# A change to a kernel

A Trainium2 kernel in Tile for eight cores. Each change is traced through the code before it is run; then its result is given, and at the end why.

## The inputs

From the reference program:

~~~python
kernel_name = 'mk_conv_seq_d2_conv_nchw64_dc40f8'
~~~

The reference program's inputs, by name, type and shape, before any split over the cores:

~~~text
x: bfloat16 [4, 64, 80, 80]
L0_conv_mask: bfloat16 [1, 1, 80, 80]
L1_conv_mask: bfloat16 [1, 1, 80, 80]
~~~

## The kernel

This version passes the check below.

~~~python
import numpy as np
import ml_dtypes
import concourse.bass as bass
import concourse.tile as tile
from concourse import mybir
from concourse.libnrt import PhysicalAddress, get_dma_mask_from_physical, logical_to_physical_core_id
from concourse.kernels.custom_comms.operand import DstId, remote_transfer
BF = mybir.dt.bfloat16
F32 = mybir.dt.float32
ACTF = mybir.ActivationFunctionType
ALU = mybir.AluOpType
AX = mybir.AxisListType
ET = mybir.EngineType
PSUM = bass.MemoryType.PSUM
W = 41
M0 = 42
FL = 1888
NT = 13
SC = 10.0
ESC = 1e-4
GRP = [list(range(8))]
CH = [(0, 4), (4, 7), (7, 10), (10, 13)]
XO = M0 + 42
def input_shard_spec():
    return {"x": ("core_a", None, None, None)}
def _tables():
    offs = [dy * W + dx for dy in (-1, 0, 1) for dx in (-1, 0, 1)]
    band = np.zeros((3, 128, 128), np.float32)
    for k in (-1, 0, 1):
        for m in range(128):
            for d in offs:
                r = m + d - 128 * k
                if 0 <= r < 128:
                    band[k + 1, r, m] = 1.0
    valid = np.zeros((128, 14), np.float32)
    for t in range(14):
        for p in range(128):
            y, x = divmod(128 * t + p, W)
            valid[p, t] = 0.0 if (y < 40 and x < 40) else -30000.0
    flags = np.ones((8, 128, 1), np.float32)
    flags[3::4, 70:] = 0.0
    return band, valid, flags
def _route(arm, peers, per):
    ps = arm.pa.phys
    base = arm.logical - arm.logical % 8
    taken, res = 0, []
    for r in peers:
        pd = logical_to_physical_core_id(base + r, arm.node_id_4, trn_type="TRN2")
        free = get_dma_mask_from_physical(ps, pd) & ~taken
        mine = [e for e in range(16) if free >> e & 1][:per]
        assert len(mine) == per, (ps, pd, per)
        m = sum(1 << e for e in mine)
        taken |= m
        res.append((PhysicalAddress.from_phys(pd), m))
    return res
def _engines(arm, src, dst):
    base = arm.logical - arm.logical % 8
    a = logical_to_physical_core_id(base + src, arm.node_id_4, trn_type="TRN2")
    b = logical_to_physical_core_id(base + dst, arm.node_id_4, trn_type="TRN2")
    return bin(get_dma_mask_from_physical(a, b)).count("1")
def kernel(tc, ins, outs):
    nc = tc.nc
    x = ins["x"]
    out = outs[0]
    band_np, valid_np, flags_np = _tables()
    d_id = nc.inline_tensor(np.eye(128).astype(ml_dtypes.bfloat16))
    d_cst = nc.inline_tensor(np.concatenate([valid_np, band_np[0], band_np[1], band_np[2]], axis=1).astype(np.float32))
    d_flag = nc.inline_tensor(flags_np.reshape(8 * 128, 1))
    pid = nc.partition_id()
    q = pid % 4
    with tc.tile_pool(name="const", bufs=1) as cp, \
         tc.tile_pool(name="img", bufs=1) as ip, \
         tc.tile_pool(name="small", bufs=2) as sp, \
         tc.tile_pool(name="pg", bufs=3, space=PSUM) as pg, \
         tc.tile_pool(name="po", bufs=1, space=PSUM) as po, \
         tc.tile_pool(name="pm", bufs=2, space=PSUM) as pm, \
         tc.manual_schedule():
        def rows41(ap, r0, n):
            return ap[:, M0 + W * r0: M0 + W * (r0 + n)].rearrange("p (a b) -> p a b", b=W)
        XX = ip.tile([128, 2, 40, 80], BF, name="XX")
        nc.sync.dma_start(XX[0:64, 0, 0:20], x[0, :, 0:40:2, :])
        nc.scalar.dma_start(XX[0:64, 0, 20:40], x[0, :, 40:80:2, :])
        nc.scalar.preload_act_table_set("natural_log_exp_and_others")
        identB = cp.tile([128, 128], BF, name="identB")
        nc.gpsimd.dma_start(identB[:], d_id[:, :])
        C = cp.tile([128, 398], F32, name="C")
        nc.gpsimd.dma_start(C[:], d_cst[:, :])
        flag = cp.tile([128, 1], F32, name="flag")
        nc.gpsimd.dma_start(flag[:], d_flag[bass.ds(pid * 128, 128), :])
        vbias = C[:, 0:14]
        bandF = [C[:, 14 + 128 * k:142 + 128 * k] for k in range(3)]
        PBs = [[ip.tile([128, FL], BF, name=f"PB{b}{v}") for v in range(2)] for b in range(2)]
        FFs = [ip.tile([128, 4, FL], BF, name=f"FF{b}") for b in range(2)]
        bTs = [ip.tile([128, 14, 2, 128], BF, name=f"bT{b}") for b in range(2)]
        As = [ip.tile([128, 13, 12, 42], BF, name=f"A{b}") for b in range(2)]
        Bs = [ip.tile([128, 14, 462], BF, name=f"B{b}") for b in range(2)]
        Ds = [ip.tile([128, 14, 462], BF, name=f"D{b}") for b in range(2)]
        Rs = [ip.tile([128, 11, 42], BF, name=f"R{b}") for b in range(2)]
        PLs = [ip.tile([128, 2, 451], BF, name=f"PL{b}") for b in range(2)]
        def zero_pb(e, b, v):
            P_ = PBs[b][v]
            e.memset(P_[:, 0:M0 + W], 0.0)
            e.memset(P_[:, M0 + 40 * W:FL], 0.0)
            c = 40 if v == 1 else 0
            e.memset(rows41(P_[:], 1, 39)[:, :, c:c + 1], 0.0)
        def zero_ff(e, b):
            e.memset(FFs[b][64:128, 0, FL - 1:FL], 0.0)
            e.memset(FFs[b][64:128, 1, FL - 41:FL], 0.0)
        zero_pb(nc.vector, 0, 1)
        zero_ff(nc.vector, 0)
        ones32 = cp.tile([128, 32], BF, name="ones32")
        nc.vector.memset(ones32[:], 1.0)
        onesb = cp.tile([128, 128], BF, name="onesb")
        nc.vector.memset(onesb[:], 1.0)
        eighth = cp.tile([128, 1], BF, name="eighth")
        nc.vector.memset(eighth[:], 0.125)
        zero_pb(nc.vector, 1, 1)
        zero_ff(nc.vector, 1)
        zero_pb(nc.gpsimd, 0, 0)
        zero_pb(nc.gpsimd, 1, 0)
        def zero_a(b):
            nc.gpsimd.memset(As[b][:, :, 0, :], 0.0)
            nc.gpsimd.memset(As[b][:, :, 1:12, 0:1], 0.0)
            nc.gpsimd.memset(As[b][:, :, 1:12, 41:42], 0.0)
        def zero_n(b):
            nc.gpsimd.memset(Rs[b][:], 0.0)
            nc.gpsimd.memset(Bs[b][0:41, 0, :], 0.0)
            nc.gpsimd.memset(Bs[b][:, 13, :], 0.0)
            nc.gpsimd.memset(Ds[b][0:1, 0, :], 0.0)
            nc.gpsimd.memset(PLs[b][:], 0.0)
        def dei(eng, b, v, h, r0, n):
            P_ = PBs[b][v]
            eng(rows41(P_[64 * h:64 * h + 64], r0 + h, n)[:, :, (1 - v):(1 - v) + 40], XX[64 * h:64 * h + 64, b, r0:r0 + n, (1 - v):80:2])
        xs = [None, None]
        Zps = [None, None]
        def PF(b, dq):
            FF, PB, bT = FFs[b], PBs[b], bTs[b]
            f = PB[1][0:64]
            dq.dma_start(FF[64:128, 0, 0:FL - 1], PB[1][0:64, 1:FL])
            dq.dma_start(FF[64:128, 1, 0:FL - W], PB[1][0:64, W:FL])
            dq.dma_start(FF[0:64, 2, bass.ds(q * 410 + XO, 451)], PB[1][0:64, bass.ds(q * 410 + XO, 451)])
            nc.gpsimd.tensor_copy(FF[0:64, 1], f)
            C2 = sp.tile([128, 16], F32, name="C2")
            nc.vector.memset(C2[:], 0.0)
            sq = sp.tile([128, 14, 64], F32, name="sq")
            pts = []
            for h in range(2):
                pt = pm.tile([128, 8, 128], BF, name="pt", tag="pm")
                pts.append(pt)
                lo, hi = 7 * h, 7 * h + 7
                for t in range(lo, hi):
                    nc.tensor.transpose(pt[:, t - lo, 0:64], PB[1][0:64, M0 + 128 * t:M0 + 128 * t + 128], identB[0:64, 0:64])
                nc.scalar.activation(sq[:, lo:hi], pt[:, 0:7, 0:64], ACTF.Square)
                if h == 1:
                    nc.vector.tensor_copy(FF[0:64, 0], f)
                yield
            for h in range(2):
                lo, hi = 7 * h, 7 * h + 7
                nc.vector.reduce_sum(C2[:, 1 + lo:1 + hi], sq[:, lo:hi], axis=AX.X)
                nc.scalar.copy(bT[:, lo:hi, 1, 0:64], pts[h][:, 0:7, 0:64])
                yield
            pn = pm.tile([128, 512], F32, name="pn", tag="pm")
            for k in range(3):
                nc.tensor.matmul(pn[:, 0:14], bandF[k], C2[:, k:k + 14], start=(k == 0), stop=(k == 2))
            yield
            n2 = sp.tile([128, 14], F32, name="n2")
            nc.vector.tensor_scalar(n2[:], pn[:, 0:14], ESC * ESC, None, op0=ALU.max)
            y0 = sp.tile([128, 14], F32, name="y0")
            nc.scalar.activation(y0[:], n2[:], ACTF.Ln)
            nc.scalar.activation(y0[:], y0[:], ACTF.Exp, scale=-0.5)
            nc.scalar.copy(FF[0:64, 3], f)
            yield
            ta = sp.tile([128, 14], F32, name="ta")
            nc.vector.scalar_tensor_tensor(ta[:], n2[:], -0.5, y0[:], op0=ALU.mult, op1=ALU.mult)
            nc.vector.tensor_tensor(ta[:], ta[:], y0[:], op=ALU.mult)
            nc.vector.scalar_tensor_tensor(y0[:], ta[:], 1.5, y0[:], op0=ALU.add, op1=ALU.mult)
            xn = sp.tile([128, 14], F32, name="xn")
            nc.vector.tensor_tensor(xn[:], n2[:], y0[:], op=ALU.mult)
            sl = sp.tile([128, 14], F32, name="sl")
            xhl = sp.tile([128, 4, 14], BF, name="xhl")
            nc.vector.tensor_copy(xhl[:, 0], xn[:])
            nc.vector.tensor_copy(xhl[:, 2:4], xn[:].unsqueeze(1).broadcast_to([128, 2, 14]))
            nc.vector.tensor_tensor(xhl[:, 1], xn[:], xhl[:, 0], op=ALU.subtract)
            nc.vector.tensor_scalar(sl[:], y0[:], SC, None, op0=ALU.mult)
            xs[b] = sl
            yield
            xp = pm.tile([56, 1024], BF, name="xp", tag="pm")
            nc.tensor.transpose(xp[:, 0:128], xhl[:].rearrange("p a b -> p (a b)"), identB[:])
            xr = sp.tile([56, 2, 128], BF, name="xr")
            nc.vector.tensor_scalar(xr[:, 1, :], xp[:, 0:128], -1.0, None, op0=ALU.mult)
            nc.vector.tensor_copy(xr[:, 0, :], xp[:, 0:128])
            dq.dma_start(FF[64:67, 3, XO:XO + 1792].rearrange("r (t f) -> r t f", f=128), xr[0:42, 1, :])
            dq.dma_start(FF[64:67, 2, XO:XO + 1792].rearrange("r (t f) -> r t f", f=128), xr[14:56, 0, :])
        def PR(b):
            PB, bT = PBs[b], bTs[b]
            for v in (1, 0):
                p0 = 64 if v else 0
                for h in range(2):
                    pt = pm.tile([128, 8, 128], BF, name="pt", tag="pm")
                    lo, hi = 7 * h, 7 * h + 7
                    for t in range(lo, hi):
                        nc.tensor.transpose(pt[:, t - lo, p0:128], PB[v][p0:128, M0 + 128 * t:M0 + 128 * t + 128], identB[p0:128, p0:128])
                    nc.scalar.copy(bT[:, lo:hi, v, p0:128], pt[:, 0:7, p0:128])
                    yield
        def zsum(b, t0, t1):
            for t in range(t0, t1):
                gq = t % 4
                nc.tensor.matmul(Zps[b][32 * gq:32 * gq + 32, 0:440].rearrange("p (a b) -> p a b", b=40), ones32[:], As[b][:, t, 1:12, 1:41], start=(t < 4), stop=(t >= 9), skip_group_check=True)
        def G(b):
            FF, A = FFs[b], As[b]
            def mv(i, off, K=128):
                a = FF[0:K, i, bass.ds(q * 410 + (M0 + off), 451)]
                return a.rearrange("p (a b) -> p a b", b=W)[:, :, 0:40]
            for t in range(NT):
                P = pg.tile([128, 512], F32, name="P")
                Pv = P[:, 0:440].rearrange("p (a b) -> p a b", b=40)
                for i, dy in enumerate((-1, 0, 1)):
                    off = dy * W - 1
                    nc.tensor.matmul(Pv, FF[:, 0, M0 + 128 * t + off:M0 + 128 * t + off + 128], mv(0, off), start=(i == 0), stop=False)
                yield
                off = -W + 1
                nc.tensor.matmul(Pv, FF[:, 1, M0 + 128 * t + off:M0 + 128 * t + off + 128], mv(1, off), start=False, stop=False)
                nc.tensor.matmul(Pv, FF[0:67, 3, XO + 128 * t:XO + 128 * t + 128], mv(2, 42, 67), start=False, stop=True)
                nc.scalar.activation(A[:, t, 1:12, 1:41], Pv, ACTF.Exp, bias=vbias[:, t:t + 1], scale=xs[b][:, t:t + 1])
                if t == 5:
                    Zps[b] = pg.tile([128, 512], F32, name="Zp", tag="z", bufs=1)
                if t in (5, 9):
                    zsum(b, t - 5, t - 1)
                yield
        def N(b, yq, wq):
            A, B, D, R = As[b], Bs[b], Ds[b], Rs[b]
            zsum(b, 8, 13)
            yield
            Zh = sp.tile([128, 440], BF, name="Zh")
            nc.scalar.copy(Zh[:], Zps[b][:, 0:440])
            yield
            zt = pm.tile([128, 512], F32, name="zt", tag="pm")
            for g in range(4):
                nc.tensor.matmul(zt[0:110, g:g + 1], Zh[:, 110 * g:110 * g + 110], eighth[:], start=True, stop=True)
            rz = sp.tile([110, 4], F32, name="rz")
            nc.vector.tensor_scalar(rz[:], zt[0:110, 0:4], 1e-20, None, op0=ALU.add)
            rc = sp.tile([110, 4], BF, name="rc")
            with nc.allow_low_precision("softmax normaliser in bf16 like the weights"):
                nc.vector.reciprocal(rc[:], rz[:])
            nc.vector.tensor_scalar(rc[:, 3:4], rc[:, 3:4], flag[0:110, 0:1], None, op0=ALU.mult)
            dg = sp.tile([110, 4, 110], BF, name="dg")
            nc.vector.tensor_tensor(dg[:], identB[0:110, 0:110].unsqueeze(1).broadcast_to([110, 4, 110]), rc[:].unsqueeze(2).broadcast_to([110, 4, 110]), op=ALU.mult)
            yield
            Rp = pm.tile([128, 512], F32, name="Rp", tag="pm")
            nc.tensor.matmul(Rp[:, 0:440], onesb[0:110, :], dg[:].rearrange("p a b -> p (a b)"), start=True, stop=True)
            nc.scalar.copy(R[:, :, 1:41], Rp[:, 0:440].rearrange("p (a b) -> p a b", b=40))
            yield
            Af = A[:].rearrange("p t a b -> p t (a b)")
            Rf = R[:].rearrange("p a b -> p (a b)")
            for (t0, t1) in CH:
                nc.vector.tensor_tensor(Af[:, t0:t1, 42:504], Af[:, t0:t1, 42:504], Rf.unsqueeze(1).broadcast_to([128, t1 - t0, 462]), op=ALU.mult)
                nc.sync.dma_start(B[41:128, t0:t1, :], Af[0:87, t0:t1, 0:462])
                yq.dma_start(B[0:41, t0 + 1:t1 + 1, :], Af[87:128, t0:t1, 0:462])
                yield
            for (t0, t1) in CH:
                nc.vector.tensor_tensor(Af[:, t0:t1, 42:504], Af[:, t0:t1, 42:504], B[:, t0:t1, :], op=ALU.add)
                nc.sync.dma_start(D[1:128, t0:t1, 1:462], Af[0:127, t0:t1, 42:503])
                wq.dma_start(D[0:1, t0 + 1:t1 + 1, 1:462], Af[127:128, t0:t1, 42:503])
                if t1 == 13:
                    wq.dma_start(D[1:17, 13, 1:462], B[0:16, 13, 0:461])
                yield
            for (t0, t1) in CH:
                nc.vector.tensor_tensor(Af[:, t0:t1, 43:504], Af[:, t0:t1, 43:504], D[:, t0:t1, 1:462], op=ALU.add)
                if t1 == 13:
                    nc.vector.tensor_tensor(D[0:17, 13, 1:462], D[0:17, 13, 1:462], B[0:17, 13, 1:462], op=ALU.add)
                yield
        def GM(b, O, vs):
            bT, A, D = bTs[b], As[b], Ds[b]
            for t in range(14):
                K = 128 if t < 13 else 17
                T = A[0:K, t, 1:12, :] if t < 13 else D[0:K, 13, :].rearrange("p (a b) -> p a b", b=42)
                for v in vs:
                    nc.tensor.matmul(O[v][:, 0:451].rearrange("p (a b) -> p a b", b=W), bT[0:K, t, v, :], T[:, :, 1:42], start=(t == 0), stop=(t == 13))
                yield
        def newO():
            return [po.tile([128, 512], F32, name=f"O{v}") for v in range(2)]
        def pl_copy(O, PL, v, p0, p1, eng):
            c = 1 - v
            src = O[v][p0:p1, 0:451].rearrange("p (a b) -> p a b", b=W)[:, :, c:c + 40]
            dst = PL[p0:p1, v, :].rearrange("p (a b) -> p a b", b=W)[:, :, c:c + 40]
            if eng is nc.vector:
                eng.tensor_copy(dst, src)
            else:
                eng.copy(dst, src)
        def EX(b):
            PL, PB = PLs[b], PBs[b]
            O = newO()
            with tc.collective(replica_groups=GRP, shared_outs=[PB[0][:], PB[1][:]], sems=3, stream=("x", b)) as cc:
                def send(k, parts):
                    for arm in tc.SwitchCoreId([ET.Pool], n=512):
                        rank = arm.logical % 8
                        g, qq = rank // 4, rank % 4
                        rt = _route(arm, [4 * g + i for i in range(4)] * len(parts), 4 // len(parts))
                        tr = []
                        for i, (v, h) in enumerate(parts):
                            j0 = 1 if (h or qq) else 0
                            j1 = 10 if (qq == 3 and not h) else 11
                            n = W * (j1 - j0)
                            o = M0 + W * (10 * qq + j0)
                            for pa, m in rt[4 * i:4 * i + 4]:
                                tr.append(remote_transfer(dst_ids=[DstId(rid=pa.rid, pnc=pa.pnc)], dma_engine_mask=m, remote_sem=cc.sems[k].sem, src=PL[64 * h:64 * h + 64, v, W * j0:W * j1], dst=PB[v][64 * h:64 * h + 64, o:o + n]))
                        cc.remote_dma_fused(tr)
                    cc.wait_inc(cc.sems[k], 16, acquire=[PB[v][64 * h:64 * h + 64] for v, h in parts])
                yield
                yield from GM(b, O, (1,))
                pl_copy(O, PL, 1, 0, 64, nc.scalar)
                send(0, [(1, 0)])
                yield
                yield from GM(b, O, (0,))
                pl_copy(O, PL, 1, 64, 128, nc.vector)
                pl_copy(O, PL, 0, 0, 128, nc.scalar)
                send(1, [(1, 1)])
                send(2, [(0, 0), (0, 1)])
                yield
        def FIN(b):
            O = newO()
            yield from GM(b, O, (0, 1))
            Y = sp.tile([64, 22, 80], BF, name="Y")
            for v in range(2):
                for h in range(2):
                    src = O[v][64 * h:64 * h + 64, 0:451].rearrange("p (a b) -> p a b", b=W)[:, :, (1 - v):(1 - v) + 40]
                    (nc.scalar.copy if v else nc.vector.tensor_copy)(Y[:, (1 - h):22:2, (1 - v):80:2], src)
            OUT = XX[:].rearrange("p b a c -> p (b a c)")
            with tc.collective(replica_groups=GRP, shared_outs=[XX[:]], sems=1, stream=("f", b)) as cc:
                for arm in tc.SwitchCoreId([ET.Pool], n=512):
                    rank = arm.logical % 8
                    g, qq = rank // 4, rank % 4
                    ((pa, m),) = _route(arm, [0], _engines(arm, rank, 0))
                    lo = 1 if qq == 0 else 2
                    hi = 21 if qq == 3 else 22
                    y0 = 20 * qq - 1 + lo
                    cc.remote_dma_fused([remote_transfer(dst_ids=[DstId(rid=pa.rid, pnc=pa.pnc)], dma_engine_mask=m, remote_sem=cc.sems[0].sem, src=Y[:].rearrange("p a b -> p (a b)")[:, lo * 80:hi * 80], dst=OUT[64 * g:64 * g + 64, y0 * 80:(y0 + hi - lo) * 80])])
                    if rank == 0:
                        cc.wait_inc(cc.sems[0], sum(_engines(arm, r, 0) for r in range(8)), acquire=[XX[:]])
            yield
        def store(b, eng):
            for g in range(2):
                eng.dma_start(out[2 * g + b].rearrange("c a e -> c (a e)"), XX[64 * g:64 * g + 64].rearrange("p b a c -> p (b a c)"))
        def drain(g):
            for _ in g:
                pass
        def step(g, n=1):
            for _ in range(n):
                if next(g, 0) == 0:
                    return
        def weave(main, plan):
            i = 0
            for _ in main:
                for fn in plan.get(i, ()):
                    fn()
                i += 1
            for k in sorted(plan):
                if k >= i:
                    for fn in plan[k]:
                        fn()
        def adv(g, n=1):
            return lambda: step(g, n)
        nc.sync.dma_start(XX[0:64, 1], x[1, :, 0:80:2, :])
        dei(nc.vector.tensor_copy, 0, 1, 0, 0, 20)
        dei(nc.scalar.copy, 0, 1, 0, 20, 20)
        pf0 = PF(0, nc.sync)
        pf1 = PF(1, nc.sync)
        pr0 = PR(0)
        pr1 = PR(1)
        step(pf0, 5)
        dei(nc.vector.tensor_copy, 1, 1, 0, 0, 40)
        step(pf0, 2)
        drain(pf0)
        nc.sync.dma_start(XX[64:128, 0], x[0, :, 1:80:2, :])
        nc.sync.dma_start(XX[64:128, 1], x[1, :, 1:80:2, :])
        zero_a(0)
        step(pf1, 1)
        zero_a(1)
        zero_n(0)
        zero_n(1)
        p = {1: [adv(pf1)], 3: [adv(pf1)], 4: [adv(pf1)],
             5: [lambda: dei(nc.vector.tensor_copy, 0, 1, 1, 0, 40)],
             6: [adv(pf1), lambda: dei(nc.vector.tensor_copy, 0, 0, 0, 0, 40)],
             8: [adv(pf1)], 10: [adv(pf1)], 12: [adv(pf1), lambda: dei(nc.vector.tensor_copy, 0, 0, 1, 0, 40)],
             14: [adv(pr0)], 17: [adv(pr0)], 18: [lambda: dei(nc.vector.tensor_copy, 1, 1, 1, 0, 40)], 20: [adv(pr0)],
             21: [lambda: dei(nc.vector.tensor_copy, 1, 0, 0, 0, 40)], 23: [adv(pr0)], 24: [lambda: dei(nc.vector.tensor_copy, 1, 0, 1, 0, 40)]}
        weave(G(0), p)
        drain(pf1)
        drain(pr0)
        def gplan(n, extra=None):
            p = {2: [adv(n)], 3: [adv(n)], 4: [adv(n)], 6: [adv(n)]}
            for i in range(12):
                p.setdefault(8 + i + i // 3, []).append(adv(n))
            for k, v in (extra or {}).items():
                p.setdefault(k, []).extend(v)
            return p
        n0 = N(0, nc.scalar, nc.gpsimd)
        weave(G(1), gplan(n0, {5: [adv(pr1)], 11: [adv(pr1)], 15: [adv(pr1)], 19: [adv(pr1)]}))
        drain(n0)
        drain(pr1)
        n1 = N(1, nc.scalar, nc.gpsimd)
        pf0 = PF(0, nc.gpsimd)
        ex0 = EX(0)
        step(ex0, 6)
        step(n1)
        step(ex0, 5)
        step(n1)
        step(ex0, 3)
        step(n1)
        step(ex0, 2)
        step(ex0, 4)
        step(n1)
        drain(ex0)
        step(n1)
        step(n1)
        step(pf0)
        step(n1)
        step(pf0)
        step(n1)
        step(pf0, 2)
        step(n1)
        step(pf0)
        step(pf0)
        step(n1)
        step(pf0)
        step(n1)
        drain(pf0)
        step(n1)
        ex1 = EX(1)
        step(n1)
        step(ex1, 5)
        step(n1)
        step(ex1, 3)
        step(n1)
        step(ex1, 3)
        drain(n1)
        drain(ex1)
        pf1 = PF(1, nc.gpsimd)
        pr0 = PR(0)
        pr1 = PR(1)
        weave(G(0), {4: [adv(pf1)], 5: [adv(pf1)], 6: [adv(pf1)], 7: [adv(pf1)], 9: [adv(pf1)], 11: [adv(pf1)], 13: [adv(pf1)], 15: [adv(pf1)],
                     16: [adv(pr0)], 18: [adv(pr0)], 20: [adv(pr0)], 22: [adv(pr0)]})
        drain(pf1)
        drain(pr0)
        n0 = N(0, nc.scalar, nc.gpsimd)
        weave(G(1), gplan(n0, {5: [adv(pr1)], 11: [adv(pr1)], 15: [adv(pr1)], 19: [adv(pr1)]}))
        drain(n0)
        drain(pr1)
        n1 = N(1, nc.scalar, nc.gpsimd)
        f0 = FIN(0)
        step(f0, 3)
        step(n1, 2)
        step(f0, 4)
        step(n1, 2)
        drain(f0)
        step(n1, 6)
        store(0, nc.scalar)
        step(n1, 3)
        f1 = FIN(1)
        step(f1, 4)
        step(n1)
        step(f1, 3)
        step(n1)
        step(f1, 3)
        drain(n1)
        drain(f1)
        store(1, nc.sync)
~~~

## The check

Each version is built for the chip and then run in the instruction-level simulator with its race detector on. The run must end, and the outputs must be finite and agree with the reference within bounds. A version can fail by a data race, a semaphore race, a deadlock, NaN or inf, wrong values, a read of memory that it has not written, or a refusal by the build. The simulator fills memory that was never written with NaN and refuses most reads of bytes that still belong to an earlier tile. Tile gives a tile its slot at its first write; tiles of one tag take their slots in the order in which the code first writes them, while other ready work may be reordered; a deadlock over slots is found when the kernel is built.

## Change 1, to the kernel above

~~~diff
--- before.py
+++ after.py
@@ -19,7 +19,8 @@
 SC = 10.0
 ESC = 1e-4
 GRP = [list(range(8))]
-CH = [(0, 4), (4, 7), (7, 10), (10, 13)]
+CH = [(0, 7), (7, 13)]
+SEG = [(0, 6), (6, 11)]
 XO = M0 + 42
 def input_shard_spec():
     return {"x": ("core_a", None, None, None)}
@@ -38,7 +39,7 @@
             y, x = divmod(128 * t + p, W)
             valid[p, t] = 0.0 if (y < 40 and x < 40) else -30000.0
     flags = np.ones((8, 128, 1), np.float32)
-    flags[3::4, 70:] = 0.0
+    flags[3::4, 60:] = 0.0
     return band, valid, flags
 def _route(arm, peers, per):
     ps = arm.pa.phys
@@ -202,18 +203,22 @@
                         nc.tensor.transpose(pt[:, t - lo, p0:128], PB[v][p0:128, M0 + 128 * t:M0 + 128 * t + 128], identB[p0:128, p0:128])
                     nc.scalar.copy(bT[:, lo:hi, v, p0:128], pt[:, 0:7, p0:128])
                     yield
-        def zsum(b, t0, t1):
+        def zsum(b, s_, t0, t1):
+            r0, r1 = SEG[s_]
+            n = 40 * (r1 - r0)
             for t in range(t0, t1):
                 gq = t % 4
-                nc.tensor.matmul(Zps[b][32 * gq:32 * gq + 32, 0:440].rearrange("p (a b) -> p a b", b=40), ones32[:], As[b][:, t, 1:12, 1:41], start=(t < 4), stop=(t >= 9), skip_group_check=True)
-        def G(b):
+                nc.tensor.matmul(Zps[b][32 * gq:32 * gq + 32, 0:n].rearrange("p (a b) -> p a b", b=40), ones32[:], As[b][:, t, 1 + r0:1 + r1, 1:41], start=(t < 4), stop=(t >= 9), skip_group_check=True)
+        def G(b, s_):
             FF, A = FFs[b], As[b]
+            r0, r1 = SEG[s_]
+            nr = r1 - r0
             def mv(i, off, K=128):
-                a = FF[0:K, i, bass.ds(q * 410 + (M0 + off), 451)]
+                a = FF[0:K, i, bass.ds(q * 410 + (M0 + off + W * r0), W * nr)]
                 return a.rearrange("p (a b) -> p a b", b=W)[:, :, 0:40]
             for t in range(NT):
                 P = pg.tile([128, 512], F32, name="P")
-                Pv = P[:, 0:440].rearrange("p (a b) -> p a b", b=40)
+                Pv = P[:, 0:40 * nr].rearrange("p (a b) -> p a b", b=40)
                 for i, dy in enumerate((-1, 0, 1)):
                     off = dy * W - 1
                     nc.tensor.matmul(Pv, FF[:, 0, M0 + 128 * t + off:M0 + 128 * t + off + 128], mv(0, off), start=(i == 0), stop=False)
@@ -221,68 +226,79 @@
                 off = -W + 1
                 nc.tensor.matmul(Pv, FF[:, 1, M0 + 128 * t + off:M0 + 128 * t + off + 128], mv(1, off), start=False, stop=False)
                 nc.tensor.matmul(Pv, FF[0:67, 3, XO + 128 * t:XO + 128 * t + 128], mv(2, 42, 67), start=False, stop=True)
-                nc.scalar.activation(A[:, t, 1:12, 1:41], Pv, ACTF.Exp, bias=vbias[:, t:t + 1], scale=xs[b][:, t:t + 1])
-                if t == 5:
+                nc.scalar.activation(A[:, t, 1 + r0:1 + r1, 1:41], Pv, ACTF.Exp, bias=vbias[:, t:t + 1], scale=xs[b][:, t:t + 1])
+                if t == 6:
                     Zps[b] = pg.tile([128, 512], F32, name="Zp", tag="z", bufs=1)
-                if t in (5, 9):
-                    zsum(b, t - 5, t - 1)
-                yield
-        def N(b, yq, wq):
+                if t in (6, 10):
+                    zsum(b, s_, t - 6, t - 2)
+                yield
+        def N(b, s_, yq, wq, mq=None):
             A, B, D, R = As[b], Bs[b], Ds[b], Rs[b]
-            zsum(b, 8, 13)
-            yield
-            Zh = sp.tile([128, 440], BF, name="Zh")
-            nc.scalar.copy(Zh[:], Zps[b][:, 0:440])
+            mq = mq or nc.sync
+            r0, r1 = SEG[s_]
+            nr = r1 - r0
+            w = 20 * nr
+            zsum(b, s_, 8, 13)
+            yield
+            Zh = sp.tile([128, 2 * w], BF, name=f"Zh{s_}")
+            nc.scalar.copy(Zh[:], Zps[b][:, 0:2 * w])
             yield
             zt = pm.tile([128, 512], F32, name="zt", tag="pm")
-            for g in range(4):
-                nc.tensor.matmul(zt[0:110, g:g + 1], Zh[:, 110 * g:110 * g + 110], eighth[:], start=True, stop=True)
-            rz = sp.tile([110, 4], F32, name="rz")
-            nc.vector.tensor_scalar(rz[:], zt[0:110, 0:4], 1e-20, None, op0=ALU.add)
-            rc = sp.tile([110, 4], BF, name="rc")
+            for g in range(2):
+                nc.tensor.matmul(zt[0:w, g:g + 1], Zh[:, w * g:w * g + w], eighth[:], start=True, stop=True)
+            rz = sp.tile([w, 2], F32, name=f"rz{s_}")
+            nc.vector.tensor_scalar(rz[:], zt[0:w, 0:2], 1e-20, None, op0=ALU.add)
+            rc = sp.tile([w, 2], BF, name=f"rc{s_}")
             with nc.allow_low_precision("softmax normaliser in bf16 like the weights"):
                 nc.vector.reciprocal(rc[:], rz[:])
-            nc.vector.tensor_scalar(rc[:, 3:4], rc[:, 3:4], flag[0:110, 0:1], None, op0=ALU.mult)
-            dg = sp.tile([110, 4, 110], BF, name="dg")
-            nc.vector.tensor_tensor(dg[:], identB[0:110, 0:110].unsqueeze(1).broadcast_to([110, 4, 110]), rc[:].unsqueeze(2).broadcast_to([110, 4, 110]), op=ALU.mult)
+            if r1 == 11:
+                nc.vector.tensor_scalar(rc[:, 1:2], rc[:, 1:2], flag[0:w, 0:1], None, op0=ALU.mult)
+            dg = sp.tile([w, 2, w], BF, name=f"dg{s_}")
+            nc.vector.tensor_tensor(dg[:], identB[0:w, 0:w].unsqueeze(1).broadcast_to([w, 2, w]), rc[:].unsqueeze(2).broadcast_to([w, 2, w]), op=ALU.mult)
             yield
             Rp = pm.tile([128, 512], F32, name="Rp", tag="pm")
-            nc.tensor.matmul(Rp[:, 0:440], onesb[0:110, :], dg[:].rearrange("p a b -> p (a b)"), start=True, stop=True)
-            nc.scalar.copy(R[:, :, 1:41], Rp[:, 0:440].rearrange("p (a b) -> p a b", b=40))
+            nc.tensor.matmul(Rp[:, 0:2 * w], onesb[0:w, :], dg[:].rearrange("p a b -> p (a b)"), start=True, stop=True)
+            nc.scalar.copy(R[:, r0:r1, 1:41], Rp[:, 0:2 * w].rearrange("p (a b) -> p a b", b=40))
             yield
             Af = A[:].rearrange("p t a b -> p t (a b)")
             Rf = R[:].rearrange("p a b -> p (a b)")
+            a0, a1 = 42 * (1 + r0), 42 * (1 + r1)
+            d0, d1 = 42 * r0, 42 * r1
+            y0 = 0 if r0 == 0 else 42 * (r0 + 1)
+            y1 = 42 * (r1 + 1) if r1 < 11 else 462
             for (t0, t1) in CH:
-                nc.vector.tensor_tensor(Af[:, t0:t1, 42:504], Af[:, t0:t1, 42:504], Rf.unsqueeze(1).broadcast_to([128, t1 - t0, 462]), op=ALU.mult)
-                nc.sync.dma_start(B[41:128, t0:t1, :], Af[0:87, t0:t1, 0:462])
-                yq.dma_start(B[0:41, t0 + 1:t1 + 1, :], Af[87:128, t0:t1, 0:462])
+                nc.vector.tensor_tensor(Af[:, t0:t1, a0:a1], Af[:, t0:t1, a0:a1], Rf[:, d0:d1].unsqueeze(1).broadcast_to([128, t1 - t0, d1 - d0]), op=ALU.mult)
+                mq.dma_start(B[41:128, t0:t1, y0:y1], Af[0:87, t0:t1, y0:y1])
+                yq.dma_start(B[0:41, t0 + 1:t1 + 1, y0:y1], Af[87:128, t0:t1, y0:y1])
                 yield
             for (t0, t1) in CH:
-                nc.vector.tensor_tensor(Af[:, t0:t1, 42:504], Af[:, t0:t1, 42:504], B[:, t0:t1, :], op=ALU.add)
-                nc.sync.dma_start(D[1:128, t0:t1, 1:462], Af[0:127, t0:t1, 42:503])
-                wq.dma_start(D[0:1, t0 + 1:t1 + 1, 1:462], Af[127:128, t0:t1, 42:503])
+                nc.vector.tensor_tensor(Af[:, t0:t1, a0:a1], Af[:, t0:t1, a0:a1], B[:, t0:t1, d0:d1], op=ALU.add)
+                mq.dma_start(D[1:128, t0:t1, d0 + 1:d1], Af[0:127, t0:t1, a0:a1 - 1])
+                wq.dma_start(D[0:1, t0 + 1:t1 + 1, d0 + 1:d1], Af[127:128, t0:t1, a0:a1 - 1])
                 if t1 == 13:
-                    wq.dma_start(D[1:17, 13, 1:462], B[0:16, 13, 0:461])
+                    wq.dma_start(D[1:17, 13, d0 + 1:d1], B[0:16, 13, d0:d1 - 1])
                 yield
             for (t0, t1) in CH:
-                nc.vector.tensor_tensor(Af[:, t0:t1, 43:504], Af[:, t0:t1, 43:504], D[:, t0:t1, 1:462], op=ALU.add)
+                nc.vector.tensor_tensor(Af[:, t0:t1, a0 + 1:a1], Af[:, t0:t1, a0 + 1:a1], D[:, t0:t1, d0 + 1:d1], op=ALU.add)
                 if t1 == 13:
-                    nc.vector.tensor_tensor(D[0:17, 13, 1:462], D[0:17, 13, 1:462], B[0:17, 13, 1:462], op=ALU.add)
-                yield
-        def GM(b, O, vs):
+                    nc.vector.tensor_tensor(D[0:17, 13, d0 + 1:d1], D[0:17, 13, d0 + 1:d1], B[0:17, 13, d0 + 1:d1], op=ALU.add)
+                yield
+        def GM(b, s_, O, vs):
             bT, A, D = bTs[b], As[b], Ds[b]
+            r0, r1 = SEG[s_]
             for t in range(14):
                 K = 128 if t < 13 else 17
                 T = A[0:K, t, 1:12, :] if t < 13 else D[0:K, 13, :].rearrange("p (a b) -> p a b", b=42)
                 for v in vs:
-                    nc.tensor.matmul(O[v][:, 0:451].rearrange("p (a b) -> p a b", b=W), bT[0:K, t, v, :], T[:, :, 1:42], start=(t == 0), stop=(t == 13))
+                    nc.tensor.matmul(O[v][:, W * r0:W * r1].rearrange("p (a b) -> p a b", b=W), bT[0:K, t, v, :], T[:, r0:r1, 1:42], start=(t == 0), stop=(t == 13))
                 yield
         def newO():
             return [po.tile([128, 512], F32, name=f"O{v}") for v in range(2)]
-        def pl_copy(O, PL, v, p0, p1, eng):
+        def pl_copy(O, PL, v, s_, p0, p1, eng):
             c = 1 - v
-            src = O[v][p0:p1, 0:451].rearrange("p (a b) -> p a b", b=W)[:, :, c:c + 40]
-            dst = PL[p0:p1, v, :].rearrange("p (a b) -> p a b", b=W)[:, :, c:c + 40]
+            r0, r1 = SEG[s_]
+            src = O[v][p0:p1, W * r0:W * r1].rearrange("p (a b) -> p a b", b=W)[:, :, c:c + 40]
+            dst = PL[p0:p1, v, W * r0:W * r1].rearrange("p (a b) -> p a b", b=W)[:, :, c:c + 40]
             if eng is nc.vector:
                 eng.tensor_copy(dst, src)
             else:
@@ -291,53 +307,71 @@
             PL, PB = PLs[b], PBs[b]
             O = newO()
             with tc.collective(replica_groups=GRP, shared_outs=[PB[0][:], PB[1][:]], sems=3, stream=("x", b)) as cc:
-                def send(k, parts):
+                def send(k, s_, parts):
+                    r0, r1 = SEG[s_]
+                    per = 4 // len(parts)
                     for arm in tc.SwitchCoreId([ET.Pool], n=512):
                         rank = arm.logical % 8
                         g, qq = rank // 4, rank % 4
-                        rt = _route(arm, [4 * g + i for i in range(4)] * len(parts), 4 // len(parts))
+                        rt = _route(arm, [4 * g + i for i in range(4)] * len(parts), per)
                         tr = []
                         for i, (v, h) in enumerate(parts):
-                            j0 = 1 if (h or qq) else 0
-                            j1 = 10 if (qq == 3 and not h) else 11
+                            j0 = max(r0, 1 if (h or qq) else 0)
+                            j1 = min(r1, 10 if (qq == 3 and not h) else 11)
                             n = W * (j1 - j0)
                             o = M0 + W * (10 * qq + j0)
                             for pa, m in rt[4 * i:4 * i + 4]:
                                 tr.append(remote_transfer(dst_ids=[DstId(rid=pa.rid, pnc=pa.pnc)], dma_engine_mask=m, remote_sem=cc.sems[k].sem, src=PL[64 * h:64 * h + 64, v, W * j0:W * j1], dst=PB[v][64 * h:64 * h + 64, o:o + n]))
                         cc.remote_dma_fused(tr)
-                    cc.wait_inc(cc.sems[k], 16, acquire=[PB[v][64 * h:64 * h + 64] for v, h in parts])
-                yield
-                yield from GM(b, O, (1,))
-                pl_copy(O, PL, 1, 0, 64, nc.scalar)
-                send(0, [(1, 0)])
-                yield
-                yield from GM(b, O, (0,))
-                pl_copy(O, PL, 1, 64, 128, nc.vector)
-                pl_copy(O, PL, 0, 0, 128, nc.scalar)
-                send(1, [(1, 1)])
-                send(2, [(0, 0), (0, 1)])
+                    return 4 * len(parts) * per
+                yield
+                yield from GM(b, 0, O, (1, 0))
+                pl_copy(O, PL, 1, 0, 0, 128, nc.scalar)
+                pl_copy(O, PL, 0, 0, 0, 128, nc.vector)
+                n0 = send(0, 0, [(1, 0), (1, 1), (0, 0), (0, 1)])
+                yield
+                yield from GM(b, 1, O, (1,))
+                pl_copy(O, PL, 1, 1, 0, 64, nc.scalar)
+                n1 = send(1, 1, [(1, 0)])
+                yield
+                yield from GM(b, 1, O, (0,))
+                pl_copy(O, PL, 1, 1, 64, 128, nc.vector)
+                pl_copy(O, PL, 0, 1, 0, 128, nc.scalar)
+                cc.wait_inc(cc.sems[0], n0, acquire=[PB[v][64 * h:64 * h + 64] for v, h in [(1, 1), (0, 0), (0, 1)]])
+                cc.wait_inc(cc.sems[1], n1, acquire=[PB[1][0:64]])
+                n2 = send(2, 1, [(1, 1), (0, 0), (0, 1)])
+                cc.wait_inc(cc.sems[2], n2, acquire=[PB[v][64 * h:64 * h + 64] for v, h in [(1, 1), (0, 0), (0, 1)]])
                 yield
         def FIN(b):
             O = newO()
-            yield from GM(b, O, (0, 1))
             Y = sp.tile([64, 22, 80], BF, name="Y")
-            for v in range(2):
-                for h in range(2):
-                    src = O[v][64 * h:64 * h + 64, 0:451].rearrange("p (a b) -> p a b", b=W)[:, :, (1 - v):(1 - v) + 40]
-                    (nc.scalar.copy if v else nc.vector.tensor_copy)(Y[:, (1 - h):22:2, (1 - v):80:2], src)
             OUT = XX[:].rearrange("p b a c -> p (b a c)")
-            with tc.collective(replica_groups=GRP, shared_outs=[XX[:]], sems=1, stream=("f", b)) as cc:
-                for arm in tc.SwitchCoreId([ET.Pool], n=512):
-                    rank = arm.logical % 8
-                    g, qq = rank // 4, rank % 4
-                    ((pa, m),) = _route(arm, [0], _engines(arm, rank, 0))
-                    lo = 1 if qq == 0 else 2
-                    hi = 21 if qq == 3 else 22
-                    y0 = 20 * qq - 1 + lo
-                    cc.remote_dma_fused([remote_transfer(dst_ids=[DstId(rid=pa.rid, pnc=pa.pnc)], dma_engine_mask=m, remote_sem=cc.sems[0].sem, src=Y[:].rearrange("p a b -> p (a b)")[:, lo * 80:hi * 80], dst=OUT[64 * g:64 * g + 64, y0 * 80:(y0 + hi - lo) * 80])])
-                    if rank == 0:
-                        cc.wait_inc(cc.sems[0], sum(_engines(arm, r, 0) for r in range(8)), acquire=[XX[:]])
-            yield
+            def ycopy(s_):
+                r0, r1 = SEG[s_]
+                for v in range(2):
+                    for h in range(2):
+                        src = O[v][64 * h:64 * h + 64, W * r0:W * r1].rearrange("p (a b) -> p a b", b=W)[:, :, (1 - v):(1 - v) + 40]
+                        (nc.scalar.copy if v else nc.vector.tensor_copy)(Y[:, 2 * r0 + (1 - h):2 * r1:2, (1 - v):80:2], src)
+            with tc.collective(replica_groups=GRP, shared_outs=[XX[:]], sems=2, stream=("f", b)) as cc:
+                def send(s_):
+                    r0, r1 = SEG[s_]
+                    for arm in tc.SwitchCoreId([ET.Pool], n=512):
+                        rank = arm.logical % 8
+                        g, qq = rank // 4, rank % 4
+                        ((pa, m),) = _route(arm, [0], _engines(arm, rank, 0))
+                        lo = max(2 * r0, 1 if qq == 0 else 2)
+                        hi = min(2 * r1, 21 if qq == 3 else 22)
+                        y0 = 20 * qq - 1 + lo
+                        cc.remote_dma_fused([remote_transfer(dst_ids=[DstId(rid=pa.rid, pnc=pa.pnc)], dma_engine_mask=m, remote_sem=cc.sems[s_].sem, src=Y[:].rearrange("p a b -> p (a b)")[:, lo * 80:hi * 80], dst=OUT[64 * g:64 * g + 64, y0 * 80:(y0 + hi - lo) * 80])])
+                        if rank == 0 and s_ == 1:
+                            for k in range(2):
+                                cc.wait_inc(cc.sems[k], sum(_engines(arm, r, 0) for r in range(8)), acquire=[XX[:]])
+                yield
+                for s_ in range(2):
+                    yield from GM(b, s_, O, (0, 1))
+                    ycopy(s_)
+                    send(s_)
+                    yield
         def store(b, eng):
             for g in range(2):
                 eng.dma_start(out[2 * g + b].rearrange("c a e -> c (a e)"), XX[64 * g:64 * g + 64].rearrange("p b a c -> p (b a c)"))
@@ -384,84 +418,109 @@
              8: [adv(pf1)], 10: [adv(pf1)], 12: [adv(pf1), lambda: dei(nc.vector.tensor_copy, 0, 0, 1, 0, 40)],
              14: [adv(pr0)], 17: [adv(pr0)], 18: [lambda: dei(nc.vector.tensor_copy, 1, 1, 1, 0, 40)], 20: [adv(pr0)],
              21: [lambda: dei(nc.vector.tensor_copy, 1, 0, 0, 0, 40)], 23: [adv(pr0)], 24: [lambda: dei(nc.vector.tensor_copy, 1, 0, 1, 0, 40)]}
-        weave(G(0), p)
+        weave(G(0, 0), p)
         drain(pf1)
+        NSTEP = [1, 3, 5, 8, 12, 15, 27, 30, 44, 47]
+        def put(p, base, steps, fn):
+            for o in steps:
+                p.setdefault(base + o, []).append(fn)
+        def stream(segs, p):
+            i = 0
+            for gen in segs:
+                for _ in gen:
+                    for fn in p.pop(i, ()):
+                        fn()
+                    i += 1
+            for k in sorted(p):
+                for fn in p.pop(k):
+                    fn()
+        def chain(*gs):
+            for g in gs:
+                yield from g
+        def layer(b0_extra, b1_extra, nxt):
+            pass
+        S = nc.sync
+        P_ = nc.gpsimd
+        n00, n01 = N(0, 0, S, P_), N(0, 1, S, P_)
+        n10, n11 = N(1, 0, S, P_), N(1, 1, nc.scalar, nc.scalar)
+        ex0 = EX(0)
+        p = {}
+        put(p, 0, NSTEP, adv(n00))
+        put(p, 26, NSTEP, adv(n01))
+        put(p, 52, NSTEP, adv(n10))
+        put(p, 6, [0], adv(pr0))
+        put(p, 8, [0], adv(pr0))
+        put(p, 14, [0, 4], adv(pr0))
+        put(p, 33, [0, 4, 8, 12], adv(pr1))
+        put(p, 52, [0], adv(ex0, 16))
+        stream([G(0, 1), G(1, 0), G(1, 1)], {k: v for k, v in p.items() if k < 78})
+        drain(n01)
         drain(pr0)
-        def gplan(n, extra=None):
-            p = {2: [adv(n)], 3: [adv(n)], 4: [adv(n)], 6: [adv(n)]}
-            for i in range(12):
-                p.setdefault(8 + i + i // 3, []).append(adv(n))
-            for k, v in (extra or {}).items():
-                p.setdefault(k, []).extend(v)
-            return p
-        n0 = N(0, nc.scalar, nc.gpsimd)
-        weave(G(1), gplan(n0, {5: [adv(pr1)], 11: [adv(pr1)], 15: [adv(pr1)], 19: [adv(pr1)]}))
-        drain(n0)
         drain(pr1)
-        n1 = N(1, nc.scalar, nc.gpsimd)
         pf0 = PF(0, nc.gpsimd)
-        ex0 = EX(0)
-        step(ex0, 6)
-        step(n1)
+        ex1 = EX(1)
+        step(n11, 1)
+        step(ex0, 4)
+        step(n11, 1)
+        step(ex0, 2)
+        step(n11, 1)
+        step(ex0, 4)
+        step(n11, 1)
         step(ex0, 5)
-        step(n1)
-        step(ex0, 3)
-        step(n1)
-        step(ex0, 2)
-        step(ex0, 4)
-        step(n1)
+        step(n11, 2)
+        drain(n10)
         drain(ex0)
-        step(n1)
-        step(n1)
+        step(ex1, 3)
         step(pf0)
-        step(n1)
+        step(ex1, 2)
         step(pf0)
-        step(n1)
+        step(ex1, 2)
+        step(n11)
+        step(ex1, 2)
+        step(pf0)
+        step(n11)
+        step(ex1, 2)
+        step(pf0)
+        step(ex1, 2)
         step(pf0, 2)
-        step(n1)
-        step(pf0)
-        step(pf0)
-        step(n1)
-        step(pf0)
-        step(n1)
+        step(ex1, 3)
         drain(pf0)
-        step(n1)
-        ex1 = EX(1)
-        step(n1)
-        step(ex1, 5)
-        step(n1)
-        step(ex1, 3)
-        step(n1)
-        step(ex1, 3)
-        drain(n1)
+        drain(n11)
+        step(ex1, 15)
         drain(ex1)
         pf1 = PF(1, nc.gpsimd)
         pr0 = PR(0)
         pr1 = PR(1)
-        weave(G(0), {4: [adv(pf1)], 5: [adv(pf1)], 6: [adv(pf1)], 7: [adv(pf1)], 9: [adv(pf1)], 11: [adv(pf1)], 13: [adv(pf1)], 15: [adv(pf1)],
-                     16: [adv(pr0)], 18: [adv(pr0)], 20: [adv(pr0)], 22: [adv(pr0)]})
-        drain(pf1)
-        drain(pr0)
-        n0 = N(0, nc.scalar, nc.gpsimd)
-        weave(G(1), gplan(n0, {5: [adv(pr1)], 11: [adv(pr1)], 15: [adv(pr1)], 19: [adv(pr1)]}))
-        drain(n0)
+        p = {}
+        put(p, 4, [0, 1, 2, 3, 5, 7, 9, 11], adv(pf1))
+        put(p, 18, [0, 2, 4, 6], adv(pr0))
+        n00, n01 = N(0, 0, S, P_), N(0, 1, S, P_)
+        n10, n11 = N(1, 0, S, P_), N(1, 1, nc.scalar, P_)
+        put(p, 26, NSTEP, adv(n00))
+        put(p, 52, NSTEP, adv(n01))
+        put(p, 78, NSTEP, adv(n10))
+        put(p, 59, [0, 4, 8, 12], adv(pr1))
+        f0 = FIN(0)
+        put(p, 78, [0], adv(f0, 16))
+        stream([G(0, 0), G(0, 1), G(1, 0), G(1, 1)], {k: v for k, v in p.items() if k < 104})
+        drain(n01)
         drain(pr1)
-        n1 = N(1, nc.scalar, nc.gpsimd)
-        f0 = FIN(0)
+        step(n11, 1)
+        step(f0, 4)
+        step(n11, 1)
+        step(f0, 2)
+        step(n11, 1)
+        step(f0, 2)
+        step(n11, 1)
         step(f0, 3)
-        step(n1, 2)
-        step(f0, 4)
-        step(n1, 2)
+        step(n11, 2)
+        drain(n10)
         drain(f0)
-        step(n1, 6)
+        f1 = FIN(1)
+        step(n11, 1)
+        step(f1, 8)
+        step(n11, 1)
+        drain(n11)
+        drain(f1)
         store(0, nc.scalar)
-        step(n1, 3)
-        f1 = FIN(1)
-        step(f1, 4)
-        step(n1)
-        step(f1, 3)
-        step(n1)
-        step(f1, 3)
-        drain(n1)
-        drain(f1)
         store(1, nc.sync)
~~~

### Trace

1. The diff, in order.
- `CH` goes from four chunks to two; `SEG = [(0, 6), (6, 11)]` splits the 11 query rows.
- `flags_np` is zeroed from partition 60 instead of 70.
- `zsum`, `G`: row ranges per segment on `As`, `FFs`, `P`; tag "z" is now filled once per segment.
- `N`: per-segment `Zh`, `rz`, `rc`, `dg`, with row slices of A, B, D, R and a new queue argument `mq`.
- `GM`, `pl_copy`: column slices of `O0`/`O1`, row slices of `PL`.
- `EX`: three sends with counts `n0`, `n1`, `n2`, and later waits.
- `FIN`: the collective opens earlier, with two sends on two semaphores into `XX`.
- Driver: `stream`, `put`, `NSTEP`; a new order of ex, pf and FIN; `store(0, nc.scalar)` moves to the end.

2. Flags and normaliser. Segment 1 has nr=5, w=100, 200 columns. Query row 10 is columns 160..199, which in group 1 (100..199) is partitions 60..99. `flags[3::4, 60:]` and `rc[:, 1:2]` under `r1 == 11` agree. Segment 0 has w=120 and 240 columns, within a bank and within 128 partitions.

3. Does the segment seam lose the row shift? Segment 0 has y0=0, y1=294, so A rows 0..6 go to B rows 0..6; the add uses B[0:252]. Segment 1 has y0=294, y1=462, so B rows 7..10 are written and the add reads B[252:462], rows 6..10. Row 6 was copied from the normalised, not yet added A row 6 by segment 0, which is the original value. The dropped index D[252] is row 6, column 0; `GM` reads columns 1:42 and the last add starts at d0+1=253, so nobody reads it. For t=13, `B[0:16, 13, 252:461]` has row 6 from segment 0 too. The seam holds.

4. `G` offsets. The largest is q=3, segment 1, `mv(2, 42, 67)`: 1230+84+246+205 = 1765, under FL=1888, and inside the 451 columns loaded from q*410+XO. In bounds.

5. Slot order for "z" (one buffer). Each `G` first writes Zp at t=6, yield 13 of that segment. The preceding segment's `N` does `zsum(b, s_, 8, 13)` at offset 1 and the Zh copy at offset 3. So the old tile is finished before the new first write. The sums cover t 0..3 at t=6, 4..7 at t=10, 8..12 in `N`. All 13 tiles are counted.

6. Tag "pm" (two buffers). `PF` holds both `pt` tiles between its steps 1 and 4. Is another "pm" tile requested then? In the first layer's tail, n11 reaches step 4 (`Rp`) and then 5 and 6 before `step(pf0)`; its steps 7 to 10 allocate no PSUM. In the second stream pf1 runs its first four steps at 4..7, n00 starts at 27, and pr0 starts at 18. No crossing occurs.

7. Step counts. `N` has 4+2+2+2 = 10 yields, matching `NSTEP`'s ten entries. n01 in the first stream ends at 26+47=73. n10 gets offsets 1, 3, 5, 8, 12, 15; its later entries are at 79 or more and filtered, and `drain(n10)` runs the rest. n00 ends at 47 before `adv(ex0, 16)` at 52, whose 16 calls are the opening yield, 14 GM yields and the copy/send yield. Segment 1 of ex0 starts after `drain(n01)`. In the second stream n00 ends at 73 before f0 at 78, and n01 ends at 99. `GM` never precedes its `N`.

8. `O` tiles. Segment 1's `start=(t == 0)` hits the bank that holds segment 0's result. The Trainium skill's PSUM page says such a matmul clears the bits and not the data, so columns 0:246 survive. Segments use disjoint columns and run one after the other. `pl_copy` reads against later PE writes in the same bank are program-ordered accesses of one tile, which the framework serializes.

9. `EX` counts. send 0: four parts, per=1, 4 senders × 4 × 1 = 16. send 1: per=4, 16. send 2: three parts, per 4//3=1, giving 12, and the wait uses the returned 12. Each semaphore serves one send. `_route` now takes engines one at a time for up to 16 entries; the masks come from an unprinted function, so whether its assertion could trip is not decidable here, though the per=2 and per=4 patterns of the passing code use all 16. Rows: segment 0 gives j 0/1..6, segment 1 gives 6..10/11, disjoint and nonempty. `PB` rows are not read until after the final wait. On Pool every core issues send 0, send 1, wait 0, wait 1, send 2, wait 2, so no wait depends on a peer's later wait. No cycle appears.

10. `PB[0]` readers before ex0's remote writes: PR(0) took all four steps in the first weave at 14, 17, 20, 23, and the collective opens at 52 with `PB` in `shared_outs`. These reads precede the opening.

11. `FIN` sends. Segment 0 rows: lo 1 or 2, hi 12; segment 1: lo 12, hi 21 or 22. They are contiguous and disjoint. On rank 0 both semaphores are waited, each for the sum of `_engines`, in the second send. Complete on its own.

12. What does `OUT` span? `XX[:].rearrange("p b a c -> p (b a c)")` has 2·40·80 = 6400 elements per partition, which is one whole 80×80 image. The destination is `OUT[64 * g:64 * g + 64, y0 * 80:...]` with y0 = 20*qq-1+lo; nothing in it depends on `b`. qq=0 starts at image row 0, and qq=3's last segment ends at row 79. So FIN(0) fills all of `XX` with image 0 of each group, and FIN(1) fills the same bytes with image 1.

13. What lies between them now? `store(b, eng)` writes `out[2 * g + b]` from `XX[64 * g:64 * g + 64]`, also the whole buffer with no `b` in the source. Before the change: `drain(f0)`, `step(n1, 6)`, `store(0, nc.scalar)`, then `f1 = FIN(1)`. After it: `drain(f0)`, `f1 = FIN(1)`, `step(f1, 8)`, `drain(n11)`, `drain(f1)`, then `store(0, nc.scalar)` and `store(1, nc.sync)`. Could the scheduler read `XX` early for store(0)? It is traced after f1's `cc.wait_inc(..., acquire=[XX[:]])` on rank 0, so tracking makes it read what f1 delivered. out[0] and out[2] receive images 1 and 3's results. No other line saves image 0.

14. Is the overwrite a race rather than a clean overwrite? f0's arrivals are waited for on rank 0 before f1's collective is opened with `shared_outs=[XX[:]]`, and no local read of `XX` stands between. Both stores only read `XX`. The accesses are ordered, and the values finite.

15. Space: `Zh0`+`Zh1` and `dg0`+`dg1` equal the old sizes and the extra `rz`/`rc` are tiny; growth is negligible.

16. Weighing: the lost image 0 is certain on every schedule. The engine mask assertion and the longer-open collectives are only open possibilities. The forecast is a run that ends with finite outputs, two of whose four images are copies of the other two and differ from the reference.

Verdict before the run: it gives wrong values (chance of passing: 3 in 100).

### Result

The version failed with a data race.

~~~text
concourse.bass_interp.WorkerRaceCondition: Worker process crashed during simulation: 5 (exit code 1), 6 (exit code 1), 8 (exit code 1)
Worker 5 raised bass_rust.RaceCondition: Multi-core race on PB01_135: prior op issued by core 4, current op issued by core 4 (detected on core 4)
READ(PB01_135) without proper synchronization with prior op WRITE(PB01_135) that updates collective_0_88 to 5, but this READ only waited on collective_0_88 >= 0.
Prior Instruction I-795 :  PL RemoteDMAHostgenTriggerAnt wait:S[monotonic_255]>=R[Pool_monotonic_255_cnt] out=[dt.bfloat16@PB01_135_set+42:[[1888, 64], [1, 246]], dt.bfloat16@PB01_135_set+42:[[1888, 64], [1, 246]], dt.bfloat16@PB01_135_set+42:[[1888, 64], [1, 246]], dt.bfloat16@PB01_135_set+42:[[1888, 64], [1, 246]], dt.bfloat16@PB01_135_set+120915:[[1888, 64], [1, 205]], dt.bfloat16@PB01_135_set+120915:[[1888, 64], [1, 205]], dt.bfloat16@PB01_135_set+120915:[[1888, 64], [1, 205]], dt.bfloat16@PB01_135_set+120915:[[1888, 64], [1, 205]], dt.bfloat16@PB00_134_set+42:[[1888, 64], [1, 246]], dt.bf [cut]
~~~

## Trying a fix

The message reports a READ of `PB01_135`, that is `PB0` with v=1, on core 4, waiting only for `collective_0_88 >= 0`. The earlier write is I-795, a remote DMA raising that semaphore to 5. Its outputs start at +42 with 246 columns and at +120915 with 205; 64 * 1888 + 83 = 120915, so this is rank 4's segment 0 send, `send(0, 0, ...)`, which includes part (1, 0). The list is cut after `PB00`, and the reader is not printed; likely it is `PF(0)` reading `PB[1][0:64]`. The change's wait on `cc.sems[0]` acquires only (1, 1), (0, 0), (0, 1). `PB[1][0:64]` is acquired for `cc.sems[1]` alone, which counts segment 1. The first wait must acquire all four parts it counts. Separately, steps 12 and 13 found that `FIN(1)` overwrites `XX` before `store(0, nc.scalar)`; that store must precede it.

~~~diff
--- before.py
+++ after.py
@@ -338,5 +338,5 @@
                 pl_copy(O, PL, 1, 1, 64, 128, nc.vector)
                 pl_copy(O, PL, 0, 1, 0, 128, nc.scalar)
-                cc.wait_inc(cc.sems[0], n0, acquire=[PB[v][64 * h:64 * h + 64] for v, h in [(1, 1), (0, 0), (0, 1)]])
+                cc.wait_inc(cc.sems[0], n0, acquire=[PB[v][64 * h:64 * h + 64] for v, h in [(1, 0), (1, 1), (0, 0), (0, 1)]])
                 cc.wait_inc(cc.sems[1], n1, acquire=[PB[1][0:64]])
                 n2 = send(2, 1, [(1, 1), (0, 0), (0, 1)])
@@ -517,4 +517,5 @@
         drain(n10)
         drain(f0)
+        store(0, nc.scalar)
         f1 = FIN(1)
         step(n11, 1)
@@ -523,4 +524,3 @@
         drain(n11)
         drain(f1)
-        store(0, nc.scalar)
         store(1, nc.sync)
~~~

Every later access to the lower half of `PB[1]` now waits for both segments' counts, and `store(0, nc.scalar)` reads `XX` before the second final collective opens. No buffer or count is added. The moved store depends only on the first final exchange, so it adds no cycle. The remaining risks are a second race hidden by the first, perhaps around the longer-open collectives, and two acquires on one buffer not both holding its readers. A pass is more likely than not. Chance of passing: 79 in 100.

The patched version passed the check.

The run confirms that the two edits, the `acquire` entry and the moved store, pass together, on the simulator and not on a chip. It proves neither alone. The `acquire` entry removes the reported fault, since readers of `PB[1][0:64]` then wait for both counts; that the reader is in `PF(0)` was guessed at a left-out line. Given up is the change's late `store(0, nc.scalar)`: `FIN(1)` follows it again. A separate buffer for image 0 might also serve.

## Why change 1 failed

The deciding rule is settled: `cc.wait_inc` executes nothing and holds no engine by default; this core's later accesses of the listed buffers wait for the count, and being traced later does not by itself make a read of another buffer wait. A read of `PB[1][0:64]` in the failing version therefore waited for `cc.sems[1]` and never for `cc.sems[0]`.

In the passing kernel, `send` built the transfers and `acquire` from the same `parts`, one semaphore per send, so the two could not differ.

On a chip, where each sender triggers send 0 fourteen `GM` steps before send 1, whose full count the read awaits, no harm is shown and only the checker objects (not run).

The trace in hindsight. Step 9 went wrong. It counted increments (16, 16, 12) and rows correctly, then closed with "`PB` rows are not read until after the final wait". That assumed the waits hold the reader, and treated "wait 0, wait 1" as instructions in Pool's order. The `acquire` lists were never compared with the parts sent. Setting `send(0, 0, [(1, 0), (1, 1), (0, 0), (0, 1)])` beside `for v, h in [(1, 1), (0, 0), (0, 1)]` shows the gap.

Step 14 also words a declaration as a wait: it says f0's arrivals "are waited for on rank 0 before f1's collective is opened", but the declaration executes nothing by default; it makes rank 0's later accesses of `XX` wait. Its conclusion holds only if opening f1's collective with `shared_outs=[XX[:]]` is itself such an access. The step does not argue this. The run does not settle it either, since in the patched version `store(0, nc.scalar)` reads `XX` in between, so the step is left open rather than refuted.

Steps 12 and 13 hold by the code: both images go to the same `XX` bytes before either store. That would give wrong values, but the race stopped the failing version first. The patched version mends it by storing image 0 before `FIN(1)`, and its outputs agreed with the reference; no run had the fault on its own.

To carry over. When a collective send is split over several semaphores, match each semaphore's `acquire=` list against every part its send writes. A buffer filled by two sends on two semaphores must be listed under both counts, unless something else orders its later accesses after the unlisted send's writes, because by default `cc.wait_inc` holds no engine, and a later access of a buffer that it does not name need not wait for its count.
